# A change to a kernel

A Trainium2 kernel in raw Bass. Each change is traced through the code before it is run; then its result is given, and at the end why.

## The inputs

From the reference program:

~~~python
kernel_name = 'mk_gnn_resnorm_d4_gnn_r8_40c523'
~~~

The reference program's inputs, by name, type and shape:

~~~text
x: float32 [6250, 96]
src: int32 [106250]
dst: int32 [106250]
edge_attr_96: float32 [106250, 96]
edge_weight: float32 [106250]
L0_gnn_Wq: float32 [96, 96]
L0_gnn_bq: float32 [96]
L0_gnn_Wk: float32 [96, 96]
L0_gnn_bk: float32 [96]
L0_gnn_We: float32 [96, 96]
L0_gnn_be: float32 [96]
L0_gnn_Wv: float32 [96, 96]
L0_gnn_bv: float32 [96]
L1_gnn_W_self1: float32 [96, 96]
L1_gnn_W_neigh1: float32 [96, 96]
L1_gnn_W_pool: float32 [96, 96]
L1_gnn_b_pool: float32 [96]
L1_gnn_W_self2: float32 [96, 96]
L1_gnn_W_neigh2: float32 [96, 96]
L1_gnn_g1: float32 [96]
L1_gnn_beta1: float32 [96]
L1_gnn_g2: float32 [96]
L1_gnn_beta2: float32 [96]
L2_gnn_weight: float32 [96, 96]
L2_gnn_bias: float32 [96]
L3_gnn_W: float32 [96, 96]
L3_gnn_bias: float32 [96]
L3_gnn_gamma: float32 [96]
L3_gnn_beta: float32 [96]
~~~

## The kernel

This version passes the check below. Parts that the changes do not touch are left out, as marked.

~~~python
from contextlib import ExitStack
import concourse.bass as bass
from concourse import mybir
P = 128
TQ = 4
QE = TQ * P
GQ = 4
GP = GQ // 2
CT = 4
CN = CT * P
HEADS = 8
RJ = 8
# ... lines 13 to 27 left out
def wait(eng, sem, value):
    if isinstance(value, int) and value <= 0:
        return
    if isinstance(sem, Signal):
        eng.wait_ge(sem.sem, value + sem.base)
    else:
        eng.wait_ge(sem, value)
def counts(done):
    return done.sem if isinstance(done, Signal) else done
class Signal:
    def __init__(self, sem, base):
        self.sem, self.base = sem, base
class Steps:
    def __init__(self, eng, sem, pin):
        self.eng, self.sem, self.n, self.pin = eng, sem, 0, pin
    def did(self, ins):
        ins.then_inc(self.sem, 1)
# ... lines 45 to 47 left out
def gnn_kernel(nc, N, E, dims, a):
    F = dims["F"]
    NT, QT, ET = node_tiles(N), q_tiles(N), edge_tiles(E)
    NP, NPQ, EP = NT * P, QT * P, ET * P
    NQ, NG = ET // TQ, ET // TQ // GQ
# ... lines 53 to 57 left out
    KV, PAIR = 2 * F, 2 * F
    SC = F + HEADS
    AGG = SC + 1
    ACC = NP + QE
# ... lines 62 to 78 left out
    with ctx:
        def sb(name, shape, dt=F32):
            return ctx.enter_context(nc.sbuf_tensor(name, shape, dt))
        def sem(name):
            return ctx.enter_context(nc.semaphore(name))
# ... lines 84 to 90 left out
        ci_table = dram("ci_table", (NP, F))
        h_table = dram("h_table", (NP, F))
# ... lines 93 to 96 left out
        iota_s = sb("iota_s", [P, P])
# ... lines 98 to 100 left out
        rank_col = sb("rank_col", [P, ET])
# ... lines 102 to 107 left out
        part_sum = sb("part_sum", [P, 2])
        part_max = sb("part_max", [P, 2])
        acc = sb("acc", [P, ACC])
# ... lines 111 to 127 left out
        rows = sb("rows", [P, GQ, TQ, KV])
        same = sb("same", [P, 2, TQ, P])
# ... lines 130 to 150 left out
        bn_a = sb("bn_a", [F, 7])
        first_only = sb("first_only", [P, GQ * QE + GQ * QE // 2 + GQ * TQ * F + 2 * QE])
        at = 0
        def carve(words):
            nonlocal at
            at += words
            return first_only[:, at - words:at]
        attr = carve(GQ * QE)[0:F1].rearrange("f (k e) -> f k e", k=GQ)
        rank_row = carve(GQ * QE // 2).bitcast(BF16).rearrange("p (k e) -> p k e", k=GQ)
        q_win = carve(GQ * TQ * F).rearrange("p (k j w) -> p k j w", k=GQ, j=TQ)
        pick = carve(2 * QE).rearrange("p (k e) -> p k e", k=2)
        at = 0
        keep_row = carve(GQ * QE // 2)[0:F].bitcast(BF16).rearrange("f (k e) -> f k e", k=GQ)
        scanned = carve(2 * QE)[0:F].rearrange("f (k e) -> f k e", k=2)
        last = carve(2 * QE).rearrange("p (k j e) -> p k j e", k=2, j=TQ)
# ... lines 166 to 171 stand in the diff
        r_wide = spare[0:F, NP:2 * NP]
        xu = spare[:, 0:NT * 2 * F].rearrange("p (t w) -> p t w", t=NT)
        at = NP
        W = RJ * P
        prep = [spare[:, at + m * W:at + (m + 1) * W] for m in range(3)]
        assert at + 3 * W + ET + 2 * NQ <= 2 * NP
        QB = 4
        assert QB * CT * F <= 3 * W
        q_all = spare[:, at:at + QB * CT * F].rearrange("p (b t w) -> p b t w", b=QB, t=CT)
        edge_i = prep[0][0:RP].bitcast(I32)
        rank_b = prep[2][0:RP, 0:W // 2].bitcast(BF16)
        edge_2 = prep[0][0:RP].bitcast(I32)
        prev_i = prep[1][0:RP].bitcast(I32)
        keep_b = prep[2][0:RP, 0:W // 2].bitcast(BF16)
        first_b = spare[:, at + 3 * W:at + 3 * W + ET].bitcast(I32)
        quad_i = spare[:, at + 3 * W + ET:at + 3 * W + ET + 2 * NQ].bitcast(I32).rearrange("p (m q) -> p m q", m=2)
        kv_out = acc[:, 0:KB * CT * KV].rearrange("p (b t w) -> p b t w", b=KB, t=CT)
# ... lines 189 to 192 left out
        bank = [ctx.enter_context(nc.psum_tensor(f"bank{n}", [P, 512], F32)) for n in range(8)]
# ... lines 194 to 199 left out
        def over(v, n):
            return v.rearrange("p (t o) -> p t o", o=1).to_broadcast([P, v.shape[-1], n])
        iota_over = iota.rearrange("p (o e) -> p o e", o=1).to_broadcast([P, TQ, P])
# ... lines 203 to 209 left out
        s_weights, s_rows, s_nodes, s_weight = sem("s_weights"), sem("s_rows"), sem("s_nodes"), sem("s_weight")
        s_beta, s_again, s_next, keep_out = sem("s_beta"), sem("s_again"), sem("s_next"), sem("keep_out")
        kv_mm, kv_act, kv_dve, kv_outs = sem("kv_mm"), sem("kv_act"), sem("kv_dve"), sems("kv_outs", KB)
        q_mm, q_scaled = sem("q_mm"), sem("q_scaled")
        q_outs = sems("q_outs", QB)
        ranked, rows_out, prep_done = sem("ranked"), sem("rows_out"), sem("prep_done")
        offs_done = sem("offs_done")
        turned_w, copied_w, prod_w, rhs_done = (sem(n) for n in ("turned_w", "copied_w", "prod_w", "rhs_done"))
        rows_in = sems("rows_in", GQ)
        attr_in, rank_in, keep_in = sems("attr_in", GP), sems("rank_in", GP), sems("keep_in", GP)
        win_in = sems("win_in", GQ)
        pick_done, q_done = sem("pick_done"), sem("q_done")
        prod_step, prod_done, score_step, clip_done, exp_done, msg_done = (
            sem(n) for n in ("prod_step", "prod_done", "score_step", "clip_done", "exp_done", "msg_done"))
# ... lines 224 to 235 stand in the diff
        node_var, node_dev = sem("node_var"), sem("node_dev")
        a_var, c_var, d_var, e_var = (Signal(node_var, m * NC) for m in range(4))
        a_dev, c_dev, d_dev, e_dev = (Signal(node_dev, m * NC) for m in range(4))
        e_var_2, e_dev_2 = sem("e_var_2"), sem("e_dev_2")
        log_done = sem("log_done")
        deg_root, bn_var, bn_dev, ci_in, ci_root = (sem(n) for n in ("deg_root", "bn_var", "bn_dev", "ci_in", "ci_root"))
        x_outs, relu_outs = sems("x_outs", 2), sems("relu_outs", 2)
        deg_done, deg_turned, deg_copied, deg_out, deg_in_wide = (
            sem(f"deg_{n}") for n in ("done", "turned", "copied", "out", "in_wide"))
        b_mean, b_mm, b_stat = sem("b_mean"), sem("b_mm"), sem("b_stat")
        b_copy, bn_done, c_part, c_both, c_slope, c_turned = (
            sem(n) for n in ("b_copy", "bn_done", "c_part", "c_both", "c_slope", "c_turned"))
        c_leak, c_act, c_scale, c_table, c_outs = sem("c_leak"), sem("c_act"), sem("c_scale"), sem("c_table"), sems("c_outs", 2)
        u_x, u_turned, u_cols, u_mm, u_done = (sem(f"u_{n}") for n in ("x", "turned", "cols", "mm", "done"))
# ... lines 250 to 259 left out
        def rolled(eng, body, parts):
            for lo, hi, _, kind in parts:
# ... lines 262 to 287 left out
        def pair_row(t, g):
            return t.rearrange("(g h) e -> g (h e)", h=2)[bass.ds(g, 1), :]
        def by_row(t):
            return t.rearrange("(p j) e -> p (j e)", j=RJ)
        def load_attr(sp, g, h):
            sp.dma_start(attr[0:F, 2 * h:2 * h + 2, :], a["attr_cols"][:, bass.ds(g * (2 * QE), 2 * QE)]).then_inc(attr_in[h], 16)
# ... lines 294 to 302 left out
        def load_windows(sp, q, k):
# ... lines 304 to 306 left out
            _, first = nc.values_load_multi_w_load_instructions(starts[0:1, bass.ds(q * TQ, TQ)], engines=[sp.engine],
                                                                min_val=0, max_val=NPQ - P, skip_runtime_bounds_check_because=NODES)
            for j in range(TQ):
                sp.dma_start(q_win[:, k, j, :], q_table[bass.ds(first[j], P), :]).then_inc(win_in[k], 16)
# ... lines 311 to 316 left out
        def store_h(sp, c):
            wait(sp, d_table, c + 1)
            sp.dma_start(rows_of(h_table, c, 0, F), half[:, c % 2, 0:len(tiles_of(c)), :]).then_inc(d_outs[c % 2], 16)
# ... lines 320 to 324 left out
        def _(sp):
# ... lines 326 to 331 left out
            def load_between(c):
# ... lines 333 to 341 left out
                if c == 4:
                    sp.dma_start(rank_col[:].bitcast(I32), a["dst_cols"]).then_inc(s_cols, 16)
# ... lines 344 to 383 left out
            def first_pass(i, kind):
                for h in range(GP):
                    g = i * GP + h
                    if not (static(i) and i == NG - 1):
# ... lines 388 to 397 left out
                        if static(i) and 0 < g < PREP // 2:
                            for c in (2 * g - 2, 2 * g - 1):
                                if c < NC:
                                    here = slice(c * CT, c * CT + len(tiles_of(c)))
                                    sp.dma_start(x_nodes[:, here, :], a["x_nodes"][:, here, :]).then_inc(s_nodes, 16)
# ... lines 403 to 434 left out
            for c in range(NC):
                wait(sp, c_table, c + 1)
                sp.dma_start(rows_of(ci_table, c, 0, F), half[:, c % 2, 0:len(tiles_of(c)), :]).then_inc(c_outs[c % 2], 16)
            sp.dma_start(weight_col[:], a["weight_cols"]).then_inc(s_weight, 16)
# ... lines 439 to 446 left out
        def edge_pass_pool(pool, table, width, freed):
            for q in range(NQ):
                k = q % GQ
                wait(pool, freed, q - GQ + 1)
                for j in range(TQ):
                    t = q * TQ + j
                    pool.indirect_dma_start(rows[:, k, j, 0:width], None, table,
                                            bass.IndirectOffsetOnAxis(ap=src_idx[:, t:t + 1], axis=0)).then_inc(rows_in[k], 16)
        @block.gpsimd
        def _(pool):
# ... lines 457 to 460 left out
            pool.iota(iota_s[:], [[1, P]], base=0, channel_multiplier=0, allow_small_or_imprecise_dtypes=True).then_inc(made_col, 1)
            pool.iota(iota_col[:], [[0, 1]], base=0, channel_multiplier=1, allow_small_or_imprecise_dtypes=True).then_inc(made_col, 1)
            pool.wait_ge(made_col, 2)
            for n, (tile, value) in enumerate(((x_cols[F:F1, 4 * CN:NPQ], 1.0), (msg[:, :, :, SC:AGG], 1.0), (acc[:, KB * CT * KV:ACC], 0.0), (x_turn[F:F1, :], 1.0))):
                wait(pool, ready_p, n)
                pool.memset(tile, value).then_inc(ready_p, 1)
            pool.wait_ge(ready_p, 4)
            pool.wait_ge(s_src, 16)
            for b in range(KB):
                wait(pool, kv_outs[b], 16 * len(range(b, NC, KB)))
            edge_pass_pool(pool, kv_table, KV, msg_done)
            for b in range(2):
                wait(pool, x_outs[b], 16 * len(range(b, NC, 2)))
                wait(pool, relu_outs[b], 16 * len(range(b, NC, 2)))
            edge_pass_pool(pool, pair_table, PAIR, passes[1].agg_done)
            for c in range(NC):
                wait(pool, c_both, c + 1)
                pool.tensor_scalar(chunk(acc_max, c), chunk(acc, c), 0.0, -0.99, ALU.min, ALU.mult).then_inc(c_slope, 1)
                wait(pool, c_slope, c + 1)
# ... lines 480 to 489 stand in the diff
            for c in range(NC):
                for m, lo in enumerate((0, 1, 4, 7, 10)):
                    if c == lo:
                        pe.wait_ge(x_in[m], 16)
                pe.wait_ge(ready_v, 2 if c == 0 else 3)
                if c == 4:
                    pe.wait_ge(ready_p, 1)
                wait(pe, kv_act, c - 1)
                wait(pe, kv_dve, upper(c - 2))
                for m, t in enumerate(tiles_of(c)):
                    mm = pe.matmul(bank[2 * (c % 2) + m // 2][:, (m % 2) * KV:(m % 2 + 1) * KV], x_cols[:, t * P:(t + 1) * P],
                                   w_kv, start=True, stop=True)
                mm.then_inc(kv_mm, 1)
            pe.wait_ge(s_weights, 16)
            def queries(c):
                wait(pe, q_scaled, c - 1)
                for m, t in enumerate(tiles_of(c, QT)):
                    mm = pe.matmul(bank[5 + c % 2][:, m * F:(m + 1) * F], x_cols[:, t * P:(t + 1) * P], w_q, start=True, stop=True)
                mm.then_inc(q_mm, 1)
# ... lines 509 to 524 left out
            def offsets(q):
                _, at = nc.values_load_multi_w_load_instructions(offs[0:1, bass.ds(q * TQ, TQ)], engines=[pe.engine],
                                                                 min_val=0, max_val=QE - P, skip_runtime_bounds_check_because=NODES)
                return at
            def window(out, nrow, at, left, right):
                for j in range(TQ):
                    here = bass.ds(at[j], P) if j else slice(0, P)
                    mm = pe.matmul(out[0:nrow, here], left(j), right(j), start=(j == 0), stop=(j == TQ - 1), skip_group_check=True)
                return mm
            s0 = passes[0]
            def factors(q, i, k, js):
# ... lines 536 to 540 left out
                for j in js:
                    pe.matmul(quad(bank[k % 2], F)[:, j, :], attr[:, k, j * P:(j + 1) * P], w_e, start=True, stop=True)
                    mm = pe.matmul(quad(bank[2 + k % 2], F)[:, j, :], pick[:, k % 2, j * P:(j + 1) * P], q_win[:, k, j, :], start=True, stop=True)
                if TQ - 1 in js:
                    mm.then_inc(q_done, 1)
            def aggregate0(q, k):
                at = offsets(q)
                wait(pe, same0_ready, q + 1)
                wait(pe, msg_done, q + 1)
                wait(pe, s0.copied, q)
                window(bank[4], AGG, at, lambda j: msg[:, k % 2, j, :], lambda j: same[:, k % 2, j, :]).then_inc(s0.agg_done.sem, 1)
            same0_ready = s0.same_done
            def turn_sums(c):
                wait(pe, s0.copied, ready(c) + 1)
                wait(pe, a_sum, c)
                pe.wait_ge(rhs_done, 1)
                for m, t in enumerate(tiles_of(c)):
                    tr = pe.transpose(bank[5][:, m * AGG:(m + 1) * AGG], acc[0:AGG, t * P:(t + 1) * P], ident[0:AGG, 0:AGG])
# ... lines 559 to 565 left out
            def pool_x(c):
                wait(pe, a_cols, c + 1)
                for m, t in enumerate(tiles_of(c)):
                    mm = pe.matmul(bank[6][:, m * F:(m + 1) * F], x_turn[:, t * P:(t + 1) * P], w_pool, start=True, stop=True)
                mm.then_inc(a_pool, 1)
# ... lines 571 to 608 left out
            s1 = passes[1]
            def turn_rows(q, i, k):
                wait(pe, rows_in[k], s1.rows + (i + 1) * 16 * TQ)
                wait(pe, scan_done, q - 1)
                for j in range(TQ):
                    tr = pe.transpose(bank[k % 2][0:F, j * P:(j + 1) * P], rows[:, k, j, F:PAIR], ident[:])
# ... lines 615 to 621 left out
            def sums(q, k, at):
                wait(pe, s1.same_done, q + 1)
                wait(pe, s1.copied, q)
                window(bank[2], F, at, lambda j: rows[:, k, j, 0:F], lambda j: same[:, k % 2, j, :]).then_inc(s1.agg_done.sem, 1)
            def count(q, k):
                for _, n, half_of in count_of(q, k):
                    wait(pe, hot_done, n + 1)
                    for j in range(TQ):
                        mm = pe.matmul(hist, hot_lo[:, half_of, j, :], hot_hi[:, half_of, j, :], start=(static(n) and n == 0 and j == 0),
                                       stop=(static(n) and n == NQ - 1 and j == TQ - 1), skip_group_check=True)
                    mm.then_inc(hist_done, 1)
            def select(q, k, at):
# ... lines 634 to 636 left out
                window(bank[4], F, at, lambda j: peak[:, j, :], lambda j: last[:, k % 2, j, :]).then_inc(sel_done, 1)
            def norm_first(c):
                here = slice(c * CN, c * CN + len(tiles_of(c)) * P)
# ... lines 640 to 642 left out
                pe.matmul(out, w_s1, x_turn[0:F, here], start=True, stop=False)
                pe.matmul(out, w_n1, acc[0:F, here], start=False, stop=True).then_inc(b_mm, 1)
            def norm_second(c):
                here = slice(c * CN, c * CN + len(tiles_of(c)) * P)
# ... lines 647 to 649 left out
                pe.matmul(out, w_s2, x_turn[0:F, here], start=True, stop=False)
                pe.matmul(out, w_n2, acc_max[0:F, here], start=False, stop=True).then_inc(b_mm, 1)
# ... lines 652 to 668 left out
                        for c in ripe(q, 2):
                            norm_second(c)
            rolled(pe, second_pass, COUNTED)
            back(NQ - 1, GQ - 1)
            select(NQ - 1, GQ - 1, places.pop(NQ - 1))
            for slot in (NQ, NQ + 1):
                for c in ripe(slot, 2):
                    norm_first(c)
                    norm_second(c)
            for c in range(NC):
                wait(pe, c_leak, c + 1)
                wait(pe, c_act, c - 3)
                for m, t in enumerate(tiles_of(c)):
                    tr = pe.transpose(bank[(0, 1, 5, 6)[c % 4]][:, m * F:(m + 1) * F], acc[0:F, t * P:(t + 1) * P], ident[0:F, 0:F])
                tr.then_inc(c_turned, 1)
# ... lines 684 to 692 stand in the diff
                for m, t in enumerate(tiles_of(c)):
                    mm = pe.matmul(pair_of_banks[c % 2][m // 2][:, (m % 2) * 2 * F:(m % 2 + 1) * 2 * F], acc[0:nrow, t * P:(t + 1) * P],
                                   rhs[:], start=True, stop=True)
                mm.then_inc(done, 1)
            s2 = passes[2]
            pe.wait_ge(ones_row, 1)
            def third_pass(i, kind):
                for k in range(GQ):
                    q = i * GQ + k
                    if side_tile(q, kind):
                        wait(pe, u_x, q + 1)
                        wait(pe, u_done, q)
                        pe.transpose(bank[3][0:F, 0:P], x_two[:, k % 2, :], ident[:]).then_inc(u_turned, 1)
                    if static(q):
                        for c in ripe(q, 1):
                            wait(pe, s2.copied, ready(c) + 1)
                            products(c, F, rhs_4, d_sum, d_mm)
                    spread(s2, q, i, k)
# ... lines 711 to 714 left out
            for c in ripe(NQ, 1):
                wait(pe, s2.copied, ready(c) + 1)
                products(c, F, rhs_4, d_sum, d_mm)
            s3 = passes[3]
            pe.wait_ge(ones_row, 2)
            def fourth_pass(i, kind):
                for k in range(GQ):
                    q = i * GQ + k
                    if static(q):
                        for c in ripe(q, 1):
                            wait(pe, s3.copied, ready(c) + 1)
                            products(c, F1, rhs_5, e_sum, e_mm)
                    spread(s3, q, i, k)
            rolled(pe, fourth_pass, PLAIN)
            for c in ripe(NQ, 1):
                wait(pe, s3.copied, ready(c) + 1)
                products(c, F1, rhs_5, e_sum, e_mm)
        @block.scalar
        def _(act):
            act.preload_act_table_set("natural_log_exp_and_others")
            for c in range(NC):
# ... lines 736 to 738 left out
                act.copy(kv_out[:, c % KB, 0:n, :], bank[2 * (c % 2)][:, 0:n * KV].rearrange("p (t w) -> p t w", t=n)).then_inc(kv_act, 1)
# ... lines 740 to 747 left out
            def copy_weights():
                act.wait_ge(turned_w, 1)
                act.copy(w2_t[:], bank[6][0:F, 0:F1])
                act.copy(rhs_u[0:F, F:2 * F], bank[5][0:F, 0:F])
                act.copy(w3_c[:], bank[5][0:F, 0:F]).then_inc(copied_w, 1)
            def copy_folded():
                act.wait_ge(prod_w, 1)
                act.copy(rhs_4[:, F:2 * F], bank[6][0:F, 0:F])
                act.copy(rhs_4[:, 0:F], w_2[0:F, :])
                act.copy(rhs_u[F:F1, F:2 * F], bank[6][F:F1, 0:F])
                act.copy(rhs_5[:, 0:F], bank[6][0:F1, F:2 * F]).then_inc(rhs_done, 1)
            def spread(q, k, dst, nrow, src, part, summed, held, copied):
                first = nc.values_load(starts[0:1, bass.ds(q * TQ, 1)], engines=[act.engine], min_val=0, max_val=N,
                                       skip_runtime_bounds_check_because=NODES)
                wait(act, copied, q)
                act.mul(part[0:nrow, k % 2:k % 2 + 1], dst[0:nrow, bass.ds(first, 1)], cont[0:nrow, bass.ds(q, 1)]).then_inc(counts(held), 1)
                wait(act, summed, q + 1)
                act.copy(dst[0:nrow, bass.ds(first + 1, QE - 1)], src[0:nrow, 1:QE])
                wait(act, held, q + 1)
                act.activation(dst[0:nrow, bass.ds(first, 1)], src[0:nrow, 0:1], ACT.Identity,
                               bias=part[0:nrow, k % 2:k % 2 + 1]).then_inc(counts(copied), 1)
            s0 = passes[0]
# ... lines 770 to 773 left out
            def spread0(q, k):
                spread(q, k, acc, AGG, bank[4], part_sum, s0.agg_done, s0.held, s0.copied)
# ... lines 776 to 780 left out
            def root_by_log(c):
                here = dev[:, c % 2, 0:len(tiles_of(c))]
                wait(act, a_var, c + 1)
                act.activation(here, moments[:, c % 2, 0:len(tiles_of(c)), 1], ACT.Ln, bias=eps[:, 0:1]).then_inc(log_done, 1)
                wait(act, log_done, c + 1)
                act.activation(here, here, ACT.Exp, scale=0.5).then_inc(counts(a_dev), 1)
            def node_x(c):
                wait(act, a_scale, c + 1)
                for m, t in enumerate(tiles_of(c)):
                    ins = act.activation(x_nodes[:, t, :], h_new[:, c % 2, m, :], ACT.Identity,
                                         bias=small[:, c % 2, 1, m:m + 1], scale=small[:, c % 2, 0, m:m + 1])
                ins.then_inc(a_x, 1)
            def node_cols(c):
                n = len(tiles_of(c))
                wait(act, a_turned_x, c + 1)
                act.copy(x_turn[0:F, c * CN:c * CN + n * P], bank[6][0:F, 0:n * P]).then_inc(a_cols, 1)
# ... lines 797 to 810 left out
            def first_pass(i, kind):
                for k in range(GQ):
# ... lines 813 to 816 left out
                    wait(act, s0.agg_done, q - 1)
# ... lines 818 to 836 left out
            act.copy(deg_t[:], bank[5][0:NT, 0:P]).then_inc(deg_copied, 1)
            s1 = passes[1]
            def peaks(q):
                wait(act, back_done, q + 1)
                wait(act, sel_done, q)
                act.copy(peak, quad(bank[3], F)).then_inc(peak_done, 1)
            def keep_part(c, second):
                wait(act, b_mm, 2 * c + 1 + second)
                act.copy(chunk(acc_max if second else acc, c), bank[5][0:F, 0:len(tiles_of(c)) * P]).then_inc(b_copy, 1)
            def second_pass(i, kind):
                for k in range(GQ):
# ... lines 848 to 854 left out
                    spread(q, k, acc, F, bank[2], part_sum, s1.agg_done, s1.held, s1.copied)
                    if behind:
                        spread(q - 1, (k - 1) % GQ, acc_max, F, bank[4], part_max, sel_done, max_held, max_copied)
# ... lines 858 to 865 left out
            spread(NQ - 1, GQ - 1, acc_max, F, bank[4], part_max, sel_done, max_held, max_copied)
# ... lines 867 to 875 left out
            def table3(c):
                wait(act, c_scale, c + 1)
                wait(act, c_outs[c % 2], c // 2 * 16)
                for m, t in enumerate(tiles_of(c)):
                    ins = act.activation(half[:, c % 2, m, :], x_nodes[:, t, :], ACT.Identity,
                                         bias=small[:, c % 2, 1, m:m + 1], scale=small[:, c % 2, 0, m:m + 1])
                ins.then_inc(c_table, 1)
            AHEAD = 3
            for c in range(AHEAD):
                shifted(c)
            for c in range(NC):
                if c + AHEAD < NC:
                    shifted(c + AHEAD)
                root(c, c_var, c_dev)
                if c > 0:
                    table3(c - 1)
            table3(NC - 1)
# ... lines 893 to 898 stand in the diff
                for c in ripe(slot, 2):
                    wait(act, d_scale, c + 1)
                    wait(act, d_outs[c % 2], c // 2 * 16)
# ... lines 902 to 907 stand in the diff
                    if side_tile(q, kind):
                        wait(act, u_turned, q - 1)
                        act.activation(x_two[:, k % 2, :], tile_row(x_nodes, q), ACT.Identity,
                                       bias=s_all[:, bass.ds(q, 1)], scale=r_all[:, bass.ds(q, 1)]).then_inc(u_x, 1)
# ... lines 912 to 918 stand in the diff
                        wait(act, u_mm, q + 1)
# ... lines 920 to 928 stand in the diff
                    wait(act, e_outs[c % 2], c // 2 * 16)
                    for m, t in enumerate(tiles_of(c)):
                        ins = act.activation(half[:, c % 2, m, :], h_new[:, c % 2, m, :], ACT.Identity,
                                             bias=small[:, c % 2, 1, m:m + 1], scale=small[:, c % 2, 0, m:m + 1])
                    ins.then_inc(e_table, 1)
                for c in ripe(slot, 1):
                    root(c, e_var, e_dev)
                for c in ripe(slot, 2):
                    root(c, e_var_2, e_dev_2, moments_2, dev_2)
# ... lines 938 to 951 stand in the diff
        def _(dve):
            dve.memset(eps[:], LN_EPS).then_inc(ready_v, 1)
            dve.memset(x_cols[F:F1, 0:CN], 1.0).then_inc(ready_v, 1)
            dve.memset(x_cols[F:F1, CN:4 * CN], 1.0).then_inc(ready_v, 1)
            st = Steps(dve, seq, pin_dve)
            def edge_rows():
                dve.wait_ge(s_edges, 16)
                by_tile = edge_i.rearrange("p (j e) -> p j e", j=RJ)
                dve.tensor_tensor(rank_b.rearrange("p (j e) -> p j e", j=RJ), by_tile, by_tile[:, :, 0:1].to_broadcast([RP, RJ, P]),
                                  ALU.subtract).then_inc(ranked, 1)
            def edge_columns():
                dve.wait_ge(s_cols, 32)
                st.did(dve.tensor_tensor(rank_col[:], rank_col[:].bitcast(I32), first_b, ALU.subtract))
                st.settle()
# ... lines 966 to 968 left out
                dve.tensor_tensor(offs[:].rearrange("o (q t) -> o q t", t=TQ), by_quad, by_quad[:, :, 0:1].to_broadcast([1, NQ, TQ]),
                                  ALU.subtract).then_inc(offs_done, 1)
                dve.tensor_tensor(cont[:], quad_i[:, 0, :], quad_i[:, 1, :], ALU.is_equal).then_inc(offs_done, 1)
            def constants():
# ... lines 973 to 975 left out
                dve.tensor_copy(iota, iota_s[:])
# ... lines 977 to 1001 left out
            def ends(step):
                if step == 0:
                    dve.wait_ge(s_next, 16)
                    st.did(dve.tensor_tensor(rank_last[:], rank_last[:].bitcast(I32), first_b, ALU.subtract))
                    st.settle()
                if step == 1:
                    st.did(dve.tensor_tensor(rank_last[:], rank_last[:], rank_col[:], ALU.not_equal))
                    st.settle()
                if step == 2:
                    st.did(dve.scalar_tensor_tensor(out=rank_last[:], in0=rank_col[:], scalar=1.0, in1=rank_last[:], op0=ALU.add, op1=ALU.mult))
                    st.settle()
                if step == 3:
# ... lines 1014 to 1016 left out
                    dve.tensor_tensor(keep_b, edge_2, prev_i, ALU.is_equal).then_inc(ranked, 1)
# ... lines 1018 to 1029 left out
            def fold_gamma():
                dve.wait_ge(rhs_done, 1)
                st.did(dve.tensor_tensor(rhs_5[:, F:2 * F], rhs_5[:, 0:F], gamma[:], ALU.mult))
                st.settle()
            def one_hot(out, base, values, q, n):
                return dve.tensor_tensor(out, base, over(values[:, bass.ds(q * TQ, TQ)], n), ALU.is_equal)
            s0 = passes[0]
            def picks(q, i, k):
                wait(dve, rank_in[k // 2], (i + 1) * 16)
                wait(dve, q_done, q - 1)
                dve.tensor_scalar(pick[:, k % 2, :], rank_row[:, k, :], iota_col[:, 0:1], None, ALU.is_equal).then_inc(pick_done, 1)
            def heads(t):
                return t.rearrange("p j (h d) -> p j h d", h=HEADS)
            def moments_of(c, tiles, done):
                for m in range(len(tiles)):
                    ins = dve.bn_stats(stats[:, c % 2, m, :], tiles[m])
                st.did(ins)
                st.settle()
                for m in range(len(tiles)):
                    ins = dve.bn_aggr(moments[:, c % 2, m, :], stats[:, c % 2, m, :])
                ins.then_inc(counts(done), 1)
            def norm_of(c, root, r, s):
# ... lines 1052 to 1055 left out
                if s is not None:
                    st.did(dve.scalar_tensor_tensor(out=s, in0=moments[:, c % 2, 0:n, 0], scalar=-1.0, in1=r, op0=ALU.mult, op1=ALU.mult))
                    st.settle()
            def nodes1(c):
                n = len(tiles_of(c))
                here = slice(c * CT, c * CT + n)
# ... lines 1062 to 1066 left out
                dve.tensor_copy(deg_in[:, here], turned[:, :, SC])
# ... lines 1068 to 1070 left out
                st.did(dve.tensor_tensor(heads(turned[:, :, 0:F]), heads(turned[:, :, 0:F]),
                                         z_inv[:, 0:n, :].rearrange("p t (h o) -> p t h o", o=1).to_broadcast([P, n, HEADS, D]), ALU.mult))
                wait(dve, a_x, c - 1)
                st.settle()
                st.did(dve.tensor_tensor(h_new[:, c % 2, 0:n, :], turned[:, :, 0:F], x_nodes[:, here, :], ALU.add))
# ... lines 1076 to 1083 left out
            def first_pass(i, kind):
                for k in range(GQ):
# ... lines 1086 to 1088 left out
                    wait(dve, rows_in[k], s0.rows + (i + 1) * 16 * TQ)
                    wait(dve, q_done, q + 1)
                    dve.tensor_tensor(prod[:], quad(bank[2 + k % 2], F), rows[:, k, :, 0:F], ALU.mult).then_inc(prod_step, 1)
                    wait(dve, prod_step, q + 1)
                    dve.tensor_tensor(prod[:], quad(bank[k % 2], F), prod[:], ALU.mult).then_inc(prod_done, 1)
# ... lines 1094 to 1097 left out
                    wait(dve, s0.agg_done, q - 1)
                    one_hot(same[:, k % 2], iota_over, rank_col, q, P).then_inc(s0.same_done.sem, 1)
# ... lines 1100 to 1102 left out
                    dve.tensor_tensor(heads(msg[:, k % 2, :, 0:F]), heads(rows[:, k, :, F:KV]),
                                      weight_of[k % 2].rearrange("p j (h o) -> p j h o", o=1).to_broadcast([P, TQ, HEADS, D]),
                                      ALU.mult).then_inc(msg_done, 1)
# ... lines 1106 to 1129 left out
            s1 = passes[1]
            def means(c):
                wait(dve, s1.copied, ready(c) + 1)
                wait(dve, deg_in_wide, 16)
                dve.tensor_tensor(chunk(acc, c), chunk(acc, c), chunk(r_wide, c), ALU.mult).then_inc(b_mean, 1)
            def node_stats(c):
                wait(dve, b_copy, 2 * c + 2)
                dve.bn_stats(bn_stat[:, 0, c, :], acc[0:F, c * CN:c * CN + valid(c)])
                dve.bn_stats(bn_stat[:, 1, c, :], acc_max[0:F, c * CN:c * CN + valid(c)]).then_inc(b_stat, 1)
            def hots(q, k):
                for of, n, half_of in count_of(q, k):
                    wait(dve, hist_done, n - 1)
                    one_hot(hot_lo[:, half_of], iota_over, src_lo, of, P)
                    one_hot(hot_hi[:, half_of], iota_over_hi, src_hi, of, NT).then_inc(hot_done, 1)
            def second_pass(i, kind):
                for k in range(GQ):
                    q = i * GQ + k
                    wait(dve, s1.agg_done, q - 1)
                    one_hot(same[:, k % 2], iota_over, rank_col, q, P).then_inc(s1.same_done.sem, 1)
                    wait(dve, sel_done, q - 1)
                    one_hot(last[:, k % 2], iota_over, rank_last, q, P).then_inc(last_done, 1)
# ... lines 1151 to 1155 left out
                    dve.tensor_tensor_scan(scanned[:, k % 2, :], keep_row[:, k, :], bank[k % 2][0:F, :],
                                           0.0 if static(q) and q == 0 else scanned[:, (k - 1) % 2, QE - 1:QE],
                                           ALU.mult, ALU.max).then_inc(scan_done, 1)
# ... lines 1159 to 1173 left out
            for m in range(2):
                ins = dve.bn_aggr(bn_mv[:, m, :], bn_stat[:, m].rearrange("p c s -> p (c s)"))
            ins.then_inc(bn_var, 1)
# ... lines 1177 to 1179 left out
            st.did(dve.tensor_tensor(bn_a[:, 0:2], bn_a[:, 0:2], bn_par[:, 0:2], ALU.mult))
            st.settle()
            st.did(dve.tensor_tensor(bn_a[:, 2:4], bn_mv[:, :, 0], bn_a[:, 0:2], ALU.mult))
            st.settle()
            st.did(dve.tensor_tensor(bn_a[:, 4:6], bn_par[:, 2:4], bn_a[:, 2:4], ALU.subtract))
# ... lines 1185 to 1189 left out
            def scale3(c):
                n = len(tiles_of(c))
                here = slice(c * CT, c * CT + n)
                norm_of(c, c_dev, r_all[:, here], s_all[:, here])
                wait(dve, c_table, c - 1)
                dve.tensor_tensor(small[:, c % 2, 0, 0:n], r_all[:, here], c_out[:, here], ALU.mult)
                dve.tensor_tensor(small[:, c % 2, 1, 0:n], s_all[:, here], c_out[:, here], ALU.mult).then_inc(c_scale, 1)
            def both(c):
                wait(dve, c_part, c + 1)
                dve.scalar_tensor_tensor(out=chunk(acc, c), in0=chunk(acc, c), scalar=bn_a[:, 0:1], in1=chunk(acc_max, c),
                                         op0=ALU.mult, op1=ALU.add).then_inc(c_both, 1)
            dve.wait_ge(bn_done, 1)
            for c in range(2):
                both(c)
            for c in range(NC):
                n = len(tiles_of(c))
                here = slice(c * CT, c * CT + n)
                if c + 2 < NC:
                    both(c + 2)
                wait(dve, c_turned, c + 1)
                st.did(dve.tensor_tensor(x_nodes[:, here, :], bank[(0, 1, 5, 6)[c % 4]][:, 0:n * F].rearrange("p (t w) -> p t w", t=n),
                                         x_nodes[:, here, :], ALU.add))
                st.settle()
                dve.sem_inc(c_act, 1)
                moments_of(c, [x_nodes[:, t, :] for t in tiles_of(c)], c_var)
                if c > 0:
# ... lines 1216 to 1221 stand in the diff
                tiles = tiles_of(c)
                wait(dve, u_done, NT)
                wait(dve, d_mm, c + 1)
                for m, t in enumerate(tiles):
                    b = (bank[0], bank[1], bank[5], bank[6])[2 * (c % 2) + m // 2][:, (m % 2) * 2 * F:(m % 2 + 1) * 2 * F]
                    ins = dve.scalar_tensor_tensor(out=xu[:, t, :], in0=b, scalar=c_in[:, t:t + 1], in1=xu[:, t, :], op0=ALU.mult, op1=ALU.add)
                st.did(ins)
                st.settle()
                dve.sem_inc(d_sum, 1)
                moments_of(c, [xu[:, t, 0:F] for t in tiles], d_var)
            def scale4(c):
                here = slice(c * CT, c * CT + len(tiles_of(c)))
                norm_of(c, d_dev, r_all[:, here], s_all[:, here])
                dve.sem_inc(d_scale, 1)
            def third_pass(i, kind):
# ... lines 1237 to 1243 stand in the diff
                        for c in ripe(q, 1):
                            nodes4(c)
            rolled(dve, third_pass, PLAIN)
            for slot in (NQ, NQ + 1):
                for c in ripe(slot, 2):
                    scale4(c)
                for c in ripe(slot, 1):
                    nodes4(c)
            s3 = passes[3]
            def centred(c):
                return [(bank[0], bank[1], bank[5], bank[6])[2 * (c % 2) + m // 2][:, (m % 2) * 2 * F:(m % 2 + 1) * 2 * F]
                        for m in range(len(tiles_of(c)))]
            def nodes5(c):
                wait(dve, v_done, NT)
                wait(dve, e_mm, c + 1)
                moments_of(c, [b[:, 0:F] for b in centred(c)], e_var)
            def sum5(c):
# ... lines 1261 to 1263 left out
                for m, t in enumerate(tiles):
                    ins = dve.scalar_tensor_tensor(out=h_new[:, c % 2, m, :], in0=centred(c)[m][:, F:2 * F], scalar=r_all[:, t:t + 1],
                                                   in1=x_nodes[:, t, :], op0=ALU.mult, op1=ALU.add)
                st.did(ins)
                st.settle()
                dve.sem_inc(e_sum, 1)
                for m in range(len(tiles)):
                    ins = dve.bn_stats(stats_2[:, c % 2, m, :], h_new[:, c % 2, m, :])
                st.did(ins)
                st.settle()
                for m in range(len(tiles)):
                    ins = dve.bn_aggr(moments_2[:, c % 2, m, :], stats_2[:, c % 2, m, :])
                ins.then_inc(e_var_2, 1)
            def scale5(c):
                n = len(tiles_of(c))
                wait(dve, e_dev_2, c + 1)
                wait(dve, e_table, c - 1)
                st.did(dve.reciprocal(small[:, c % 2, 0, 0:n], dev_2[:, c % 2, 0:n]))
                st.settle()
                dve.scalar_tensor_tensor(out=small[:, c % 2, 1, 0:n], in0=moments_2[:, c % 2, 0:n, 0], scalar=-1.0,
                                         in1=small[:, c % 2, 0, 0:n], op0=ALU.mult, op1=ALU.mult).then_inc(e_scale, 1)
            def nodes5_at(slot):
                for c in ripe(slot, 3):
                    scale5(c)
                for c in ripe(slot, 2):
                    sum5(c)
                for c in ripe(slot, 1):
                    nodes5(c)
            def fourth_pass(i, kind):
# ... lines 1293 to 1302 stand in the diff
                                                 scalar=r_all[:, bass.ds(q, 1)], in1=beta_row, op0=ALU.mult, op1=ALU.add).then_inc(v_plus, 1)
                    if static(q):
                        nodes5_at(q)
            dve.wait_ge(s_weight, 16)
            rolled(dve, fourth_pass, WITH_SIDE)
            for slot in (NQ, NQ + 1, NQ + 2):
                nodes5_at(slot)
_MATRICES = [('L0_gnn_Wk', 'L0_gnn_bk'), ('L0_gnn_Wv', 'L0_gnn_bv'), ('L0_gnn_Wq', 'L0_gnn_bq'), ('L0_gnn_We', 'L0_gnn_be'),
             ('L1_gnn_W_pool', 'L1_gnn_b_pool'), ('L2_gnn_weight', 'L2_gnn_bias'), ('L1_gnn_W_self1', None),
             ('L1_gnn_W_self2', None), ('L1_gnn_W_neigh1', None), ('L1_gnn_W_neigh2', None), ('L3_gnn_W', None)]
_COLUMNS = ['L1_gnn_g1', 'L1_gnn_g2', 'L1_gnn_beta1', 'L1_gnn_beta2']
_ROWS = ['L2_gnn_bias', 'L3_gnn_bias', 'L3_gnn_gamma', 'L3_gnn_beta']
def laid_out(inputs):
    import numpy as np
    x = np.asarray(inputs["x"])
# ... lines 1318 to 1322 left out
    def padded(v, rows, value):
        out = np.full((rows,) + v.shape[1:], value, v.dtype)
# ... lines 1325 to 1328 left out
    before = np.full((et * P,), -1, dst.dtype)
    before[1:] = dp[:-1]
    after = np.full((et * P,), -1, dst.dtype)
# ... lines 1332 to 1363 left out
~~~

## The check

Each version is built for the chip and then run in the instruction-level simulator with its race detector on. The run must end, and the outputs must be finite and agree with the reference within bounds. A version can fail by a data race, a semaphore race, a deadlock, NaN or inf, wrong values, a read of memory that it has not written, or a refusal by the build. The simulator fills memory that was never written with NaN and refuses most reads of bytes that still belong to an earlier tile.

## Change 1, to the kernel above

~~~diff
--- before.py
+++ after.py
@@ -166,6 +166,9 @@
         peak = carve(TQ * F).rearrange("p (j f) -> p j f", j=TQ)
         hot_lo = carve(QE).bitcast(BF16).rearrange("p (k j e) -> p k j e", k=2, j=TQ)
         hot_hi = carve(TQ * 64).bitcast(BF16).rearrange("p (k j e) -> p k j e", k=2, j=TQ)[:, :, :, 0:NT]
+        at = 0
+        parts = carve(2 * 3 * TQ * F // 2).bitcast(BF16).rearrange("p (k m j f) -> p k m j f", k=2, m=3, j=TQ)
+        same_b = carve(2 * TQ * P // 2).bitcast(BF16).rearrange("p (k j e) -> p k j e", k=2, j=TQ)
         weight_col = src_hi
         x_cols = acc_max[0:F1, 0:NPQ]
         x_turn = spare[0:F1, 0:NP]
@@ -224,12 +227,15 @@
         turn_done, scan_done, back_done, peak_done, last_done, sel_done, hot_done, hist_done = (
             sem(n) for n in ("turn_done", "scan_done", "back_done", "peak_done", "last_done", "sel_done", "hot_done", "hist_done"))
         max_held, max_copied = sem("max_held"), sem("max_copied")
+        weighted, first_part, first_left, second_part, split_done = (
+            sem(n) for n in ("weighted", "first_part", "first_left", "second_part", "split_done"))
         edge_sems = [sem(n) for n in ("same_done", "agg_done", "held", "copied")]
         class Pass:
             def __init__(self, n):
                 self.n = n
                 self.same_done, self.agg_done, self.held, self.copied = (Signal(x, n * NQ) for x in edge_sems)
                 self.rows = n * NG * 16 * TQ
+                self.part = (n - 2) * NQ
         passes = [Pass(n) for n in range(4)]
         a_turned, a_sum, a_scale, a_x, a_turned_x, a_cols, a_pool, a_relu = (
             sem(f"a_{n}") for n in ("turned", "sum", "scale", "x", "turned_x", "cols", "pool", "relu"))
@@ -480,10 +486,10 @@
                 pool.tensor_tensor(chunk(acc, c), chunk(acc, c), chunk(acc_max, c), ALU.add).then_inc(c_leak, 1)
             for b in range(2):
                 wait(pool, c_outs[b], 16 * len(range(b, NC, 2)))
-            edge_pass_pool(pool, ci_table, F, passes[2].agg_done)
+            edge_pass_pool(pool, ci_table, F, Signal(split_done, passes[2].part))
             for b in range(2):
                 wait(pool, d_outs[b], 16 * len(range(b, NC, 2)))
-            edge_pass_pool(pool, h_table, F, passes[3].agg_done)
+            edge_pass_pool(pool, h_table, F, Signal(split_done, passes[3].part))
         @block.tensor
         def _(pe):
             pe.wait_ge(s_kv, 16)
@@ -684,9 +690,14 @@
             def spread(s, q, i, k):
                 at = offsets(q)
                 wait(pe, s.same_done, q + 1)
-                wait(pe, rows_in[k], s.rows + (i + 1) * 16 * TQ)
+                wait(pe, split_done, s.part + q + 1)
                 wait(pe, s.copied, q - 1)
-                window(bank[2 + 2 * (k % 2)], F, at, lambda j: rows[:, k, j, 0:F], lambda j: same[:, k % 2, j, :]).then_inc(s.agg_done.sem, 1)
+                for j in range(TQ):
+                    here = bass.ds(at[j], P) if j else slice(0, P)
+                    for m in range(3):
+                        mm = pe.matmul(bank[2 + 2 * (k % 2)][0:F, here], parts[:, k % 2, m, j, :], same_b[:, k % 2, j, :],
+                                       start=(j == 0 and m == 0), stop=(j == TQ - 1 and m == 2), skip_group_check=True)
+                mm.then_inc(s.agg_done.sem, 1)
             pair_of_banks = ((bank[0], bank[1]), (bank[5], bank[6]))
             def products(c, nrow, rhs, freed, done):
                 wait(pe, freed, c - 1)
@@ -893,6 +904,13 @@
             s2 = passes[2]
             def tile_row(t, q):
                 return t[:, bass.ds(q, 1), :].rearrange("p o f -> p (o f)")
+            def split(s, q, i, k, ready_rows, value):
+                n = s.part + q
+                wait(act, ready_rows, value)
+                wait(act, s.agg_done, q - 1)
+                act.copy(parts[:, k % 2, 0], rows[:, k, :, 0:F]).then_inc(first_part, 1)
+                wait(act, first_left, n + 1)
+                act.copy(parts[:, k % 2, 1], rows[:, k, :, 0:F]).then_inc(second_part, 1)
             def nodes4(slot):
                 for c in ripe(slot, 1):
                     root(c, d_var, d_dev)
@@ -902,6 +920,8 @@
                     for m, t in enumerate(tiles_of(c)):
                         ins = act.mul(half[:, c % 2, m, :], xu[:, t, F:2 * F], r_all[:, t:t + 1])
                     ins.then_inc(d_table, 1)
+            def spread2(q, k):
+                spread(q, k, acc, F, bank[2 + 2 * (k % 2)], part_sum, s2.agg_done, s2.held, s2.copied)
             def third_pass(i, kind):
                 for k in range(GQ):
                     q = i * GQ + k
@@ -912,7 +932,9 @@
                         wait(act, u_turned, q + 1)
                         wait(act, u_mm, q - 1)
                         act.copy(x_two_t[0:F, k % 2, :], bank[3][0:F, 0:P]).then_inc(u_cols, 1)
-                    spread(q, k, acc, F, bank[2 + 2 * (k % 2)], part_sum, s2.agg_done, s2.held, s2.copied)
+                    split(s2, q, i, k, rows_in[k], s2.rows + (i + 1) * 16 * TQ)
+                    if q > 0:
+                        spread2(q - 1, (k - 1) % GQ)
                     if static(q):
                         nodes4(q)
                     if side_tile(q, kind):
@@ -920,9 +942,12 @@
                         act.copy(tile_row(xu, q), bank[3][:, P:P + 2 * F]).then_inc(u_done, 1)
             act.wait_ge(ones_row, 1)
             rolled(act, third_pass, WITH_SIDE)
+            spread2(NQ - 1, GQ - 1)
             for slot in (NQ, NQ + 1):
                 nodes4(slot)
             s3 = passes[3]
+            def spread3(q, k):
+                spread(q, k, acc, F, bank[2 + 2 * (k % 2)], part_sum, s3.agg_done, s3.held, s3.copied)
             def nodes5(slot):
                 for c in ripe(slot, 3):
                     wait(act, e_scale, c + 1)
@@ -938,14 +963,17 @@
             def fourth_pass(i, kind):
                 for k in range(GQ):
                     q = i * GQ + k
+                    split(s3, q, i, k, weighted, q + 1)
                     if side_tile(q, kind):
                         wait(act, v_plus, q + 1)
                         act.activation(tile_row(x_nodes, q), x_plus[:, k % 2, :], ACT.Identity,
                                        bias=s_all[:, bass.ds(q, 1)]).then_inc(v_done, 1)
-                    spread(q, k, acc, F, bank[2 + 2 * (k % 2)], part_sum, s3.agg_done, s3.held, s3.copied)
+                    if q > 0:
+                        spread3(q - 1, (k - 1) % GQ)
                     if static(q):
                         nodes5(q)
             rolled(act, fourth_pass, WITH_SIDE)
+            spread3(NQ - 1, GQ - 1)
             for slot in (NQ, NQ + 1, NQ + 2):
                 nodes5(slot)
         @block.vector
@@ -1216,6 +1244,14 @@
                     scale3(c - 1)
             scale3(NC - 1)
             s2 = passes[2]
+            def split(s, q, k):
+                n = s.part + q
+                here = rows[:, k, :, 0:F]
+                wait(dve, first_part, n + 1)
+                dve.tensor_tensor(here, here, parts[:, k % 2, 0], ALU.subtract).then_inc(first_left, 1)
+                wait(dve, second_part, n + 1)
+                wait(dve, first_left, n + 1)
+                dve.tensor_tensor(parts[:, k % 2, 2], here, parts[:, k % 2, 1], ALU.subtract).then_inc(split_done, 1)
             dve.memset(x_two_t[F:F1, :, :], 1.0).then_inc(ones_row, 1)
             dve.memset(acc[F:F1, 0:NP], 1.0).then_inc(ones_row, 1)
             def nodes4(c):
@@ -1237,7 +1273,8 @@
                 for k in range(GQ):
                     q = i * GQ + k
                     wait(dve, s2.agg_done, q - 1)
-                    one_hot(same[:, k % 2], iota_over, rank_col, q, P).then_inc(s2.same_done.sem, 1)
+                    one_hot(same_b[:, k % 2], iota_over, rank_col, q, P).then_inc(s2.same_done.sem, 1)
+                    split(s2, q, k)
                     if static(q):
                         for c in ripe(q, 2):
                             scale4(c)
@@ -1293,10 +1330,10 @@
                 for k in range(GQ):
                     q = i * GQ + k
                     wait(dve, s3.agg_done, q - 1)
-                    for j in range(TQ):
-                        at = bass.ds(q * TQ + j, 1)
-                        ins = dve.tensor_scalar(same[:, k % 2, j, :], iota_s[:], rank_col[:, at], weight_col[:, at], ALU.is_equal, ALU.mult)
-                    ins.then_inc(s3.same_done.sem, 1)
+                    one_hot(same_b[:, k % 2], iota_over, rank_col, q, P).then_inc(s3.same_done.sem, 1)
+                    wait(dve, rows_in[k], s3.rows + (i + 1) * 16 * TQ)
+                    dve.tensor_tensor(rows[:, k, :, 0:F], rows[:, k, :, 0:F], over(weight_col[:, q * TQ:(q + 1) * TQ], F), ALU.mult).then_inc(weighted, 1)
+                    split(s3, q, k)
                     if side_tile(q, kind):
                         wait(dve, v_done, q - 1)
                         dve.scalar_tensor_tensor(out=x_plus[:, k % 2, :], in0=xu[:, bass.ds(q, 1), 0:F].rearrange("p o f -> p (o f)"),
~~~

### Trace

1. The hunks in order.
   - Carve: `at = 0` restarts `first_only`. `parts` is bf16 [P,2,3,TQ,F] and `same_b` is bf16 [P,2,TQ,P].
   - Semaphores: five new ones (`weighted`, `first_part`, `first_left`, `second_part`, `split_done`), and `self.part = (n - 2) * NQ`.
   - Pool: the gathers of passes 2 and 3 are freed by `Signal(split_done, part)` instead of `agg_done`.
   - PE `spread`: waits for `split_done` instead of `rows_in`, and issues 12 bf16 matmuls into bank 2 or 4.
   - ACT: a new `split`; `spread2` and `spread3` now run one trip late, with a tail call after each loop.
   - DVE: a new `split`. The one-hot goes to `same_b`. In pass 3 the weight multiplies `rows` in place.

2. Space. Slices starting at partition F are consistent with F = 96, the second dimension of `x` in the inputs; the constant itself is left out. With it, `parts` takes 2*3*4*96/2 = 1152 words and `same_b` takes 512, ending at word 1664. `first_only` has far more. The bf16 view of 1152 words holds 2304 = 2*3*4*96 elements, and 512 words hold 1024 = 2*4*128. Both rearranges fit. `at` is later reset by `at = NP`, so the new carve disturbs no later offset.

3. Do old tenants still live there? Words 0 to 1664 hold `keep_row` (1024 words) and the start of `scanned`; both belong to the second pass. ACT's tail `spread(NQ - 1, GQ - 1, acc_max, ...)` waits for `sel_done`, which follows the last scan, back-transposes and peak. DVE reaches pass 2 only after `c_turned` of every chunk, downstream of the same results. ACT's first write into `parts` also waits for `rows_in` of pass 2, which follows all `c_outs`. All carves of `first_only` are printed, and no pass 2 operand is among them.

4. Pass 2, q = 0, k = 0, n = 0.
   - ACT waits `rows_in[0]` at base + 64, copies fp32 rows to bf16 part 0, `first_part` = 1.
   - DVE waits 1, subtracts part 0 from `rows` in place, `first_left` = 1.
   - ACT waits 1, copies the rest to part 1, `second_part` = 1.
   - DVE waits for both and writes part 2, `split_done` = 1.
   - PE waits `part + q + 1` = 1.
   Each same-engine read after write on DVE has a wait: `wait(dve, first_left, n + 1)` stands before the second subtraction. The engine page of the Trainium skill says DRAIN alone does not make that safe, and here the semaphore does.

5. Middle trip q = 6, k = 2, slot 0. ACT waits `agg_done` 5, so PE has finished q = 4, the last user of slot 0. DVE waits the same before writing `same_b[:, 0]`. DVE's own reads of the old part 0 and part 1 ended before `split_done` of q = 4, which PE awaited. No overwrite race arises.

6. Does Pool refill a slot too early? For q = 4, slot 0, it waits `split_done` 1. That increment is on the instruction that follows both ACT copies and both DVE reads of `rows[:, 0]`; PE no longer reads `rows` in these passes. In pass 3 the first four gathers have values at most 0 and skip the wait. They follow `d_outs` of all chunks, which need the last `copied` and so the last split. For q = 4 in pass 3 the wait is NQ + 1, the first split of that pass. The handover is covered by `wait(pool, d_outs[b], ...)`.

7. Does the late spread cause a cycle? At trip q, PE `products` may need `copied` = q. ACT gives it in trip q through `spread2(q - 1)`. Before that ACT needs `u_turned` q+1, which PE issues before `products`, and `first_left` of q, which DVE gives before `nodes4`. `agg_done` q came from PE's trip q-1. PE's `spread` at q needs `copied` q-1, given in ACT's trip q-1. The bodies of `ripe` and `ready` are left out; the tail `ripe(NQ, 1)` matches chunks ready at NQ-1. The tail `spread2(NQ - 1, GQ - 1)` gives `copied` = NQ before the tail `nodes4`. The chain always moves.

8. Pass 3, trip q. DVE waits `rows_in`, multiplies, `weighted` = q+1; ACT waits that; the split counts run from NQ + q + 1. ACT then waits `v_plus` q+1. DVE issues it after its split, which needs only ACT's split, already placed ahead of the wait. `spread3(q - 1)` needs `agg_done` q from PE's trip q-1. DVE `nodes5` needs `e_mm`, PE needs `copied` q, and ACT gives that after `v_plus`. This order also ends.

9. Slots of the late spread: for k = 0, `(k - 1) % GQ` = 3, odd, so bank 4, and q-1 was written with k = 3 into bank 4. PE meanwhile writes bank 2. With k = 2, `spread2` uses k = 1, bank 4, and PE writes bank 2. `copied` q-1 guards the reuse after two trips.

10. Matmul flags. `start` is true only for j = 0, m = 0 at columns 0:P. The PSUM page of the Trainium skill says this clears the bits of the whole bank over the written quadrants. m = 1, 2 then add at the same columns; later windows overwrite clear columns and add on overlaps. bf16 operands with fp32 output are legal for TensorE. Three bf16 parts keep about 24 bits, the one-hot 0/1 is exact, and weight times row before the sum equals row times weighted one-hot.

11. Dynamic trips. `if static(q):` shows q may be a register expression. `if q > 0:` on an expression must count as true; a rolled stretch beginning after the first group would need just that. `weight_col[:, q * TQ:(q + 1) * TQ]` is a plain slice where other lines use `bass.ds`. Its width is TQ after simplification, and `i*128:(i+1)*128` is a documented form of dynamic slice. `rolled` and `static` are left out, so neither gives a shown refusal; it remains the main risk. `over` needs an integer `v.shape[-1]`, which is 4 if the difference folds.

12. Reads of named data: `weight_col` is covered by `dve.wait_ge(s_weight, 16)`. `iota_over` and `rank_col` already served pass 2. In-place `tensor_tensor` with equal access patterns is element by element.

13. Weighing. No race, cycle or arithmetic fault appears in the printed lines. The riskiest new access is the in-place subtraction on `rows` between two ACT reads, closed by `wait(dve, first_part, n + 1)` and `wait(act, first_left, n + 1)`. A build refusal of the plain slice is the likeliest alternative. The forecast is a pass, with moderate confidence.

Verdict before the run: it passes the check (chance of passing: 60 in 100).

### Result

The version passed the check. It also gave the right result on a Trainium2 chip.

## Why change 1 passed

A near version deadlocked:

~~~text
DeadlockException: Deadlock detected!
simulate(): machine quiescent with 18 timeline(s) still parked — deadlock:
  Core 0: DVE waits for ACT, ACT waits for DVE.
  Core 0: DVE is stuck at I-86817 (TensorTensor, 
~~~

From that version to this one:

~~~diff
--- before.py
+++ after.py
@@ -964,9 +964,9 @@
                 for k in range(GQ):
                     q = i * GQ + k
+                    split(s3, q, i, k, weighted, q + 1)
                     if side_tile(q, kind):
                         wait(act, v_plus, q + 1)
                         act.activation(tile_row(x_nodes, q), x_plus[:, k % 2, :], ACT.Identity,
                                        bias=s_all[:, bass.ds(q, 1)]).then_inc(v_done, 1)
-                    split(s3, q, i, k, weighted, q + 1)
                     if q > 0:
                         spread3(q - 1, (k - 1) % GQ)
~~~

The easiest place to break is the two-way handshake that `split` adds between ACT and DVE in the fourth pass. In trip q, DVE issues the weighting multiply (`weighted`). It then enters its `split`, where the first subtraction waits for `first_part`. Only after that does it issue the instruction that increments `v_plus`.

ACT feeds `first_part` and also waits for `v_plus` at q + 1. The passing code puts `split(s3, q, i, k, weighted, q + 1)` ahead of `wait(act, v_plus, q + 1)`. Both ACT copies are thus issued first, DVE finishes its split, and `v_plus` follows.

The near version put that call after the side tile. ACT then parked on `v_plus`, which DVE issues only past its split, while DVE parked on `first_part`, which ACT issues only in the call below. The message fits: "DVE waits for ACT, ACT waits for DVE", with DVE stuck at a TensorTensor. That is likely `dve.tensor_tensor(here, here, parts[:, k % 2, 0], ALU.subtract)`, though the printed message does not name the semaphores.

The rule comes from the code: each engine runs its own stream in order, so neither may wait for something that the other issues only behind a wait on an increment the first has yet to issue. The third pass has no `v_plus` wait, and the ACT waits ahead of `split` there are not on later DVE work.

The trace in hindsight. The forecast was right. Step 8 decided it: `v_plus` comes after DVE's split, which needs only ACT's split, "already placed ahead of the wait". The near version's deadlock confirms that this order matters. Step 13 named the in-place subtraction as the riskiest access instead of this order, but step 8 had closed the order. Step 6 is slightly off: the `split_done` increment is on the second DVE read of `rows` itself, not on an instruction that follows both reads; its conclusion holds, since the increment comes when that read completes. Step 2 took F = 96 from the shape of `x`, since the constant is left out. Steps 7 and 11 rested on left-out `ripe`, `ready`, `rolled` and `static`. The result settles step 11's doubts only for this kernel: the build accepts the plain slice `q * TQ:(q + 1) * TQ` and `if q > 0:` with the q that the left-out `rolled` gives; it does not show that a register expression would be accepted there. The simulator and the chip run both gave the right result.

To carry over. When a change adds a handshake in both directions between two in-order engines, compare the order of every other wait between them in the same trip. Until an engine has issued its own side of the handshake, it may not wait for an increment that the other issues only after waiting for that side.
